# A change to a kernel

A Trainium2 kernel in raw Bass. Each change is traced through the code before it is run; then its result is given, and at the end why.

## The inputs

The reference program's inputs, by name, type and shape:

~~~text
dense_ctx: float32 [512, 16]
ids: int32 [512, 32]
tbl_0: float32 [1250, 32]
tbl_1: float32 [125000, 32]
tbl_2: float32 [125000, 32]
tbl_3: float32 [125000, 32]
tbl_4: float32 [12500, 32]
tbl_5: float32 [12500, 32]
tbl_6: float32 [1250, 32]
tbl_7: float32 [1250, 32]
tbl_8: float32 [125000, 32]
tbl_9: float32 [12500, 32]
tbl_10: float32 [12500, 32]
tbl_11: float32 [125000, 32]
tbl_12: float32 [12500, 32]
tbl_13: float32 [1000, 32]
tbl_14: float32 [125000, 32]
tbl_15: float32 [1000, 32]
tbl_16: float32 [12500, 32]
tbl_17: float32 [125000, 32]
tbl_18: float32 [1000, 32]
tbl_19: float32 [12500, 32]
tbl_20: float32 [1000, 32]
tbl_21: float32 [1000, 32]
tbl_22: float32 [1000, 32]
tbl_23: float32 [1000, 32]
tbl_24: float32 [1250, 32]
tbl_25: float32 [1000, 32]
tbl_26: float32 [1250, 32]
tbl_27: float32 [1000, 32]
tbl_28: float32 [1000, 32]
tbl_29: float32 [1000, 32]
tbl_30: float32 [1250, 32]
tbl_31: float32 [1250, 32]
W_top1: float32 [272, 512]
b_top1: float32 [512]
W_top2: float32 [512, 256]
b_top2: float32 [256]
W_top3: float32 [256, 1]
L0_rec_filter_0: float32 [1, 1024, 128]
L0_rec_filter_1: float32 [1, 4096, 128]
~~~

## The kernel

This version passes the check below. Parts that the changes do not touch are left out, as marked.

~~~python
from contextlib import ExitStack
import numpy as np
import concourse.bass as bass
from concourse import mybir
F32 = mybir.dt.float32
F32R = mybir.dt.float32r
I32 = mybir.dt.int32
U32 = mybir.dt.uint32
ALU = mybir.AluOpType
ACT = mybir.ActivationFunctionType
AX = mybir.AxisListType
B, F, D, N, DENSE = 512, 32, 32, 128, 16
# ... lines 13 to 21 stand in the diff
COLS = TG * P
KP = 5
SH = P // F
BANK = 512
HB = BANK // N
NK = F // HB
RING = 6
SLOTS = 3
BUFS = 3
LASTK = KP - 1
WHOLE = 2
SPLIT = KP - WHOLE
WARM_UP = 22
W1_LOADS = 4
ACT_BANKS = ((0, 1, 3, 5, 6),) * TG
DVE_BANKS = tuple(tuple(k for k in range(NK) if k not in a) for a in ACT_BANKS)
FOLD = F // 4
HALVES = 2
def signals(banks, g, u, k):
    if k < 0:
        g, u, k = (g, u - 1, k + NK) if u else (g.plus(-1), TG - 1, k + NK)
    return g.times(sum(map(len, banks)), sum(map(len, banks[:u])) + sum(x <= k for x in banks[u]))
class Group:
    def __init__(self, i, r):
        self.i, self.r = (i if 0 <= r < SLOTS else i + r // SLOTS), r % SLOTS
    def plus(self, n):
        return Group(self.i, self.r + n)
    def times(self, k, add=0):
        return self.i * (SLOTS * k) + (self.r * k + add)
    def uses(self, k):
        return self.i * k + k
def wait(engine, semaphore, value):
    if not isinstance(value, int) or value > 0:
        engine.wait_ge(semaphore, value)
def over_groups(engine, body):
    body(Group(0, 0), 0)
    body(Group(0, 1), 1)
    loops = (GROUPS - 2) // SLOTS - 1
    with engine.Fori(0, loops) as i:
        for r in range(2, 2 + SLOTS):
            body(Group(i, r), None)
# ... lines 63 to 69 stand in the diff
            return ctx.enter_context(nc.sbuf_tensor(name, shape, dt))
        def sem(name):
            return ctx.enter_context(nc.semaphore(name))
        et = nc.dram_tensor("et_scratch", [2 * F, B * D], F32, kind="Internal").ap()
        ids_sb = sb("ids_sb", [P, TILES], I32)
        idf = sb("idf", [P, TILES])
        neg = sb("neg", [P, TILES])
        bounds_sb = sb("bounds_sb", [P, 3])
        rows = sb("rows", [P, TILES], U32)
        rows_now = sb("rows_now", [P, SLOTS, TG], U32)
        gat = sb("gat", [P, SLOTS, TG * D])
        es = sb("es", [P, SLOTS, TG, F])
        first = sb("first", [P, COLS])
        second = sb("second", [P, KP, COLS])
        z = sb("z", [P, KP, COLS])
        z_hi = sb("z_hi", [P, KP, COLS], F32R)
        z_lo = sb("z_lo", [P, KP, COLS], F32R)
        copy_sb = sb("copy_sb", [P, 2])
        c = sb("c", [P, COLS])
        c_hi = sb("c_hi", [P, SLOTS, COLS], F32R)
        c_lo = sb("c_lo", [P, SLOTS, COLS], F32R)
        w0_sum = sb("w0_sum", [P, KP, N])
        w0_hi = sb("w0_hi", [P, KP, N], F32R)
        w0_lo = sb("w0_lo", [P, KP, N], F32R)
# ... lines 94 to 102 stand in the diff
        dense_x_r = sb("dense_x_r", [STACK, B], F32R)
        dense_w_r = sb("dense_w_r", [STACK, TOP1], F32R)
# ... lines 105 to 110 stand in the diff
        wt2_sb = sb("wt2_sb", [P, TOP1 // P, TOP2])
        bt2_sb = sb("bt2_sb", [P, TOP2 // P])
        wt3_sb = sb("wt3_sb", [P, TOP2 // P])
        y_sb = sb("y_sb", [1, B])
        w1_raw, w0_raw = (prod[:, b, :, :, :].rearrange("p a n t -> p (a n t)").rearrange("p (h n) -> p h n", n=N)
                          for b in range(2))
        w0a_sb = w0_raw[:, 0:KP, :]
        w0b_sb = w0_raw[:, KP:2 * KP, :]
        a1_hi, a1_lo = (x[:, 0:TOP1 // P * HB, :].rearrange("p (k h) n -> p k (h n)", h=HB) for x in (w1_hi, w1_lo))
        a2 = second[:, 0:2, :]
        wt2_hi, wt2_lo = (x[:, 0:2, :].rearrange("p a (k n) -> p (a k) n", n=TOP2) for x in (z_hi, z_lo))
        h1_hi, h1_lo = z_hi[:, 3, :], z_lo[:, 3, :]
        ps_y = ctx.enter_context(nc.psum_tensor("ps_y", [P, RING, BANK], F32))
        ps_c = ctx.enter_context(nc.psum_tensor("ps_c", [P, COLS], F32))
        ps_h1 = ctx.enter_context(nc.psum_tensor("ps_h1", [P, B], F32))
        ids_in = sem("ids_in")
        w0_in = sem("w0_in")
        w1_in = [sem(f"w1_in{n}") for n in range(W1_LOADS)]
        top_in = sem("top_in")
        rows_step = sem("rows_step")
# ... lines 131 to 138 stand in the diff
        gathered = [sem(f"gathered{s}") for s in range(SLOTS)]
        et_written = sem("et_written")
        pairs_in = [sem(f"pairs_in{k}") for k in range(KP)]
        es_ready = sem("es_ready")
        z_ready = sem("z_ready")
        z_hi_ready = sem("z_hi_ready")
        z_lo_ready = sem("z_lo_ready")
        l0_done = sem("l0_done")
        c_ready = sem("c_ready")
        c_hi_ready = sem("c_hi_ready")
        c_lo_ready = sem("c_lo_ready")
        first_c_hi = sem("first_c_hi")
        first_c = sem("first_c")
        first_c_lo = sem("first_c_lo")
        h0_done = sem("h0_done")
        y_ready = sem("y_ready")
        act_scaled = sem("act_scaled")
# ... lines 156 to 163 stand in the diff
        h1_lo_ready = sem("h1_lo_ready")
        last_h1_lo = sem("last_h1_lo")
        top_hi_ready = sem("top_hi_ready")
        top_lo_ready = sem("top_lo_ready")
        a1_hi_ready = sem("a1_hi_ready")
        a1_lo_ready = sem("a1_lo_ready")
        mm_top = sem("mm_top")
        act_top = sem("act_top")
        y_out = sem("y_out")
        block = ctx.enter_context(nc.Block())
        def buffer_of(g, u):
            return (TG * g.r + u) % BUFS
        def before(g, u, n=1):
            return (g, u - n) if u >= n else (g.plus(-1), u + TG - n)
# ... lines 178 to 185 stand in the diff
            sp.dma_start(bounds_sb[:, :], bounds).then_inc(ids_in, 16)
# ... lines 187 to 192 stand in the diff
            def pairs(g):
                cols = g.times(COLS)
                sp.wait_ge(gathered[g.r], g.uses(16 * TG))
                sp.sem_inc(sp_passed, 1)
                for copy in range(2):
                    here = et[copy * F:(copy + 1) * F, bass.ds(cols, COLS)].rearrange("f (b c) -> b f c", b=BT)
                    sp.dma_start(here, gat[:, g.r, :]).then_inc(et_written, 16)
                sp.wait_ge(et_written, g.times(32, 32))
                sp.sem_inc(sp_passed, 1)
                wait(sp, z_ready, g.times(KP))
                sp.sem_inc(sp_passed, 1)
                row = B * D
                lead = et[0:1, bass.ds(cols, COLS)]
                def shifted(rows_on, step):
                    return bass.AP(tensor=lead.tensor, offset=lead.offset + rows_on * row,
                                   ap=[[row, F], [step, SH], [1, COLS]])
                sp.dma_start(first[:, :], shifted(0, 0)).then_inc(pairs_in[0], 16)
                for k in range(KP):
                    sp.dma_start(second[:, k, :], shifted(SH * k, row if k < LASTK else 0)).then_inc(pairs_in[k], 16)
            pairs(Group(0, 0))
            for g in range(1, SLOTS):
                pairs(Group(0, g))
            sp.dma_start(wt1_sb[:, :, :], wt1[0:2 * P, :].rearrange("(k p) n -> p k n", p=P)).then_inc(top_in, 16)
            sp.dma_start(dense_w_sb[:, :], dense_w).then_inc(top_in, 16)
            sp.dma_start(wt2_sb[:, :, :], wt2.rearrange("(k p) n -> p k n", p=P)).then_inc(top_in, 16)
            sp.dma_start(wt3_sb[:, :], wt3).then_inc(top_in, 16)
            sp.dma_start(bt2_sb[:, :], bt2).then_inc(top_in, 16)
            sp.dma_start(dense_x_sb[:, :], dense_x).then_inc(top_in, 16)
            def body(g, number):
                if number is None or number + SLOTS < GROUPS:
                    pairs(g.plus(SLOTS))
            over_groups(sp, body)
            sp.wait_ge(act_top, 3)
            sp.dma_start(y, y_sb[:, :]).then_inc(y_out, 16)
            sp.wait_ge(y_out, 16)
        @block.gpsimd
        def _(pool):
            def gather(g, tiles):
                if 0 in tiles:
                    stage(g)
                for u in tiles:
                    pool.indirect_dma_start(
                        out=gat[:, g.r, u * D:(u + 1) * D], out_offset=None, in_=table,
                        in_offset=bass.IndirectOffsetOnAxis(ap=rows_now[:, g.r, u:u + 1], axis=0),
                    ).then_inc(gathered[g.r], 16)
            def stage(g):
                if not isinstance(g.i, int) or g.i > 0:
                    pool.wait_ge(es_ready, g.times(1, 1 - SLOTS))
                    pool.wait_ge(et_written, g.times(32, 32 * (1 - SLOTS)))
                nc.gpsimd.tensor_copy(rows_now[:, g.r, :], rows[:, bass.ds(g.times(TG), TG)]).then_inc(rows_staged, 1)
                pool.wait_ge(rows_staged, g.times(1, 1))
                pool.sem_inc(pool_passed, 1)
            def split_z(g, k):
                pool.wait_ge(z_hi_ready, g.times(SPLIT, k + 1 - WHOLE))
                wait(pool, l0_done, g.times(1))
                nc.gpsimd.tensor_tensor(z_lo[:, k, :], z[:, k, :], z_hi[:, k, :].bitcast(F32),
                                        ALU.subtract).then_inc(z_lo_ready, 1)
            def multiply(g, k):
                pool.wait_ge(pairs_in[k], g.times(32, 32) if k == 0 else g.times(16, 16))
                if k < WHOLE:
                    wait(pool, l0_done, g.times(1))
                else:
                    wait(pool, z_lo_ready, g.times(SPLIT, k + 1 - KP))
                nc.gpsimd.tensor_tensor(z[:, k, :], first[:, :], second[:, k, :], ALU.mult).then_inc(z_ready, 1)
            def fold(g, u):
                last_bank = 2 * FOLD // HB - 1
                pool.wait_ge(act_scaled, signals(ACT_BANKS, g, u, last_bank))
                pool.wait_ge(dve_scaled, signals(DVE_BANKS, g, u, last_bank))
                buf = buffer_of(g, u)
                low, high = prod[:, buf, 0:FOLD // 2, :, :], prod[:, buf, FOLD // 2:FOLD, :, :]
                nc.gpsimd.tensor_tensor(high, high, low, ALU.add).then_inc(folded, 1)
            pool.wait_ge(rows_step, 5)
            for g in range(SLOTS):
                gather(Group(0, g), range(TG))
            Z_AT_FIRST = {0: ((1, 0), (1, 1), (1, 2)), 1: ((1, 3), (1, 4)), 3: ((2, 0),)}
            Z_LO_AT_FIRST = {1: (2,), 2: (3, 4)}
            Z_AT = {0: ((1, 1), (1, 2), (1, 3)), 1: ((1, 4),), 3: ((2, 0),)}
            Z_LO_AT = {1: (2, 3), 2: (4,)}
            def body(g, number):
                more = number is None or number + 1 < GROUPS
                for u in range(TG):
                    products = (Z_AT_FIRST if number == 0 else Z_AT).get(u, ())
                    splits = (Z_LO_AT_FIRST if number == 0 else Z_LO_AT).get(u, ()) if more else ()
                    for n in range(max(len(products), len(splits))):
                        if n < len(products) and (number is None or number + products[n][0] < GROUPS):
                            multiply(g.plus(products[n][0]), products[n][1])
                        if n < len(splits):
                            split_z(g.plus(1), splits[n])
# ... lines 281 to 293 stand in the diff
            nc.gpsimd.tensor_tensor(h1_lo[:, early], h1[:, early], h1_hi[:, early].bitcast(F32),
                                    ALU.subtract).then_inc(h1_lo_ready, 1)
        @block.scalar
        def _(act):
            def split_z(g, k):
                act.wait_ge(z_ready, g.times(KP, k + 1))
                wait(act, l0_done, g.times(1))
                nc.scalar.activation(z_hi[:, k, :], z[:, k, :], ACT.Copy,
                                     scale=copy_sb[:, 0:1] if k == LASTK else 1.0).then_inc(z_hi_ready, 1)
            def rectify(g, tiles=slice(0, TG), hi_ready=c_hi_ready, ready=c_ready):
                act.wait_ge(l0_done, g.times(1, 1))
                cols = slice(tiles.start * P, tiles.stop * P)
                nc.scalar.activation(c_hi[:, g.r, cols], ps_c[:, cols], ACT.Relu).then_inc(hi_ready, 1)
                wait(act, h0_done, g.times(1))
                nc.scalar.activation(c[:, cols], ps_c[:, cols], ACT.Relu).then_inc(ready, 1)
            def rectify_hi(g):
                act.wait_ge(l0_done, g.times(1, 1))
                nc.scalar.activation(c_hi[:, g.r, :], ps_c[:, :], ACT.Relu).then_inc(c_hi_ready, 1)
            def rectify_whole(g):
# ... lines 313 to 320 stand in the diff
                        act.wait_ge(es_ready, g.times(1, 1))
                    wait(act, reduced, g.times(TG * HALVES, (u + 1 - BUFS) * HALVES))
                act.wait_ge(y_ready, g.times(TG * NK, u * NK + k + 1))
                for j in range(HB):
                    h = HB * k + j
                    last = nc.scalar.activation(prod[:, buffer_of(g, u), h // 2, :, h % 2],
                                                ps_y[:, bank_of(g, u, k), j * N:(j + 1) * N], ACT.Copy,
                                                scale=es[:, g.r, u, h:h + 1])
                last.then_inc(act_scaled, 1)
            for k in range(NK):
                act.wait_ge(w1_in[k * W1_LOADS // NK], 16)
                nc.scalar.activation(w1_hi[:, k * HB:(k + 1) * HB, :], w1_raw[:, k * HB:(k + 1) * HB, :],
                                     ACT.Copy).then_inc(w1_hi_ready, 1)
            for k in range(WHOLE, KP):
                if k == LASTK:
                    act.wait_ge(w0_in, 48)
                split_z(Group(0, 0), k)
            rectify(Group(0, 0), slice(0, 1), first_c_hi, first_c)
            rectify(Group(0, 0), slice(1, TG))
            act.wait_ge(w_ready, 3)
            def body(g, number):
                more = number is None or number + 1 < GROUPS
                for u in range(TG):
                    for k in range(NK):
                        if k in ACT_BANKS[u]:
                            scale(g, u, k)
# ... lines 347 to 365 stand in the diff
                            rectify_whole(g.plus(1))
# ... lines 367 to 376 stand in the diff
                nc.scalar.activation(a1_hi[:, j, :], ps_a1[j], ACT.Relu).then_inc(a1_hi_ready, 1)
            for j in range(TOP2 // P):
# ... lines 379 to 385 stand in the diff
            nc.vector.tensor_copy(idf[:, :], ids_sb[:, :]).then_inc(rows_step, 1)
            dve.wait_ge(rows_step, 1)
            nc.vector.tensor_scalar(neg[:, :], idf[:, :], 0.0, bounds_sb[:, 1:2], ALU.is_lt, ALU.mult).then_inc(rows_step, 1)
            dve.wait_ge(rows_step, 2)
            nc.vector.tensor_tensor(idf[:, :], idf[:, :], neg[:, :], ALU.add).then_inc(rows_step, 1)
            dve.wait_ge(rows_step, 3)
# ... lines 392 to 403 stand in the diff
            nc.vector.tensor_copy(w0_hi[:, :, :], w0_sum[:, :, :]).then_inc(w0_step, 1)
            dve.wait_ge(w0_step, 2)
            nc.vector.tensor_tensor(w0_lo[:, 0:LASTK, :], w0_sum[:, 0:LASTK, :], w0_hi[:, 0:LASTK, :].bitcast(F32),
                                    ALU.subtract).then_inc(w_ready, 1)
            nc.vector.scalar_tensor_tensor(out=w0_lo[:, LASTK, :], in0=w0_hi[:, LASTK, :].bitcast(F32), scalar=copy_sb[:, 1:2],
# ... lines 409 to 415 stand in the diff
            def split_c(g, tiles=slice(0, TG), ready=c_ready, lo_ready=c_lo_ready):
                dve.wait_ge(ready, g.times(1, 1))
                cols = slice(tiles.start * P, tiles.stop * P)
                nc.vector.tensor_tensor(c_lo[:, g.r, cols], c[:, cols], c_hi[:, g.r, cols].bitcast(F32),
                                        ALU.subtract).then_inc(lo_ready, 1)
            def rest_c(g):
                dve.wait_ge(c_hi_ready, g.times(1, 1))
                nc.vector.scalar_tensor_tensor(out=c_lo[:, g.r, :], in0=ps_c[:, :], scalar=0.0, in1=c_hi[:, g.r, :].bitcast(F32),
                                               op0=ALU.max, op1=ALU.subtract).then_inc(c_lo_ready, 1)
# ... lines 425 to 432 stand in the diff
                        dve.wait_ge(es_ready, g.times(1, 1))
                    wait(dve, reduced, g.times(TG * HALVES, (u + 1 - BUFS) * HALVES))
                dve.wait_ge(y_ready, g.times(TG * NK, u * NK + k + 1))
                fields = slice(HB * k, HB * (k + 1))
                pairs = slice(HB // 2 * k, HB // 2 * (k + 1))
                nc.vector.tensor_tensor(
                    prod[:, buffer_of(g, u), pairs, :, :],
                    ps_y[:, bank_of(g, u, k), :].rearrange("p (a n t) -> p a n t", n=N, t=2),
                    es[:, g.r, u, fields].rearrange("p (a t) -> p a t", t=2).unsqueeze(2).to_broadcast([P, HB // 2, N, 2]),
                    ALU.mult).then_inc(dve_scaled, 1)
            def reduce(g, u, half):
                if half == 0:
# ... lines 445 to 458 stand in the diff
                last = nc.vector.tensor_tensor(w1_lo[:, part, :], w1_raw[:, part, :],
                                               w1_hi[:, part, :].bitcast(F32), ALU.subtract)
            last.then_inc(w_ready, 1)
            turn(Group(0, 0))
            for k in range(KP):
                multiply(Group(0, 0), k)
            for k in range(WHOLE, KP):
                dve.wait_ge(z_hi_ready, k + 1 - WHOLE)
                nc.vector.tensor_tensor(z_lo[:, k, :], z[:, k, :], z_hi[:, k, :].bitcast(F32),
                                        ALU.subtract).then_inc(z_lo_ready, 1)
            split_c(Group(0, 0), slice(0, 1), first_c, first_c_lo)
            split_c(Group(0, 0), slice(1, TG))
            sum_h0(Group(0, 0))
            dve.wait_ge(z_lo_ready, SPLIT)
            dve.wait_ge(w_ready, 3)
            def stack_rest(rounded, whole, at, rows):
                dve.wait_ge(top_hi_ready, at)
                nc.vector.tensor_tensor(rounded[rows, :], whole[rows, :], rounded[rows, :].bitcast(F32),
                                        ALU.subtract).then_inc(stacked_rest, 1)
            def body(g, number):
                more = number is None or number + 1 < GROUPS
                for u in range(TG):
# ... lines 481 to 508 stand in the diff
            for j in range(TOP1 // P):
                dve.wait_ge(a1_hi_ready, j + 1)
                nc.vector.scalar_tensor_tensor(out=a1_lo[:, j, :], in0=ps_a1[j], scalar=0.0, in1=a1_hi[:, j, :].bitcast(F32),
                                               op0=ALU.max, op1=ALU.subtract).then_inc(a1_lo_ready, 1)
        @block.tensor
        def _(pe):
            def layer0(g, k):
                if k == 0:
# ... lines 517 to 527 stand in the diff
                nc.tensor.matmul(ps_c[:, :], w0_hi[:, k, :], high, start=(k == 0), stop=False)
                nc.tensor.matmul(ps_c[:, :], w0_lo[:, k, :], high, start=False, stop=False)
                nc.tensor.matmul(ps_c[:, :], w0_hi[:, k, :], low, start=False, stop=False)
            def layer1(g, u, k, number):
                if number is None or number > 0 or NK * u + k >= RING:
                    wait(pe, act_scaled, signals(ACT_BANKS, g, u, k - RING))
                    wait(pe, dve_scaled, signals(DVE_BANKS, g, u, k - RING))
                out = ps_y[:, bank_of(g, u, k), :]
                hi, lo = (x[:, g.r, u * P:(u + 1) * P] for x in (c_hi, c_lo))
                w_hi, w_lo = (x[:, k * HB:(k + 1) * HB, :].rearrange("p h n -> p (h n)") for x in (w1_hi, w1_lo))
                nc.tensor.matmul(out, hi, w_hi, start=True, stop=False)
                nc.tensor.matmul(out, hi, w_lo, start=False, stop=False)
                if number == 0 and u == 0 and k == 0:
                    pe.wait_ge(first_c_lo, 1)
# ... lines 542 to 552 stand in the diff
                nc.tensor.matmul(ps_y[:, 0, :], w0_hi[:, 0, :], w0_hi[:, 0:BANK // N, :].rearrange("p k n -> p (k n)"),
                                 start=True, stop=True)
            for k in range(KP):
                layer0(Group(0, 0), k)
            pe.wait_ge(w_ready, 3)
            Z_USED_AT_FIRST = ((1, 1), (1, 4), (2, 2), (2, 5), (2, 7))
            Z_USED_AT = ((0, 6), (1, 2), (1, 6), (2, 2), (2, 6))
            def body(g, number):
                more = number is None or number + 1 < GROUPS
                z_used_at = Z_USED_AT_FIRST if number == 0 else Z_USED_AT
                for u in range(TG):
                    if number == 0 and u == 0:
                        pe.wait_ge(first_c_hi, 1)
                    elif u == (1 if number == 0 else 0):
                        pe.wait_ge(c_hi_ready, g.times(1, 1))
                    for k in range(NK):
# ... lines 569 to 583 stand in the diff
                nc.tensor.matmul(ps_a1[j], wt1_lo[:, 0, cols], h0_hi[:, :], start=False, stop=False)
                nc.tensor.matmul(ps_a1[j], wt1_hi[:, 0, cols], h0_lo[:, :], start=False, stop=False)
# ... lines 586 to 591 stand in the diff
                add_h1(j, early, wt1_lo, h1_hi, False)
# ... lines 593 to 604 stand in the diff
                add_h1(j, late, wt1_lo, h1_hi, False)
# ... lines 606 to 611 stand in the diff
                    cols = slice(j * P, (j + 1) * P)
                    nc.tensor.matmul(ps_a2[j], wt2_hi[:, k, cols], a1_hi[:, k, :], start=(k == 0), stop=False)
                    nc.tensor.matmul(ps_a2[j], wt2_lo[:, k, cols], a1_hi[:, k, :], start=False, stop=False)
                pe.wait_ge(a1_lo_ready, k + 1)
                for j in range(TOP2 // P):
                    last = nc.tensor.matmul(ps_a2[j], wt2_hi[:, k, j * P:(j + 1) * P], a1_lo[:, k, :],
                                            start=False, stop=(k == TOP1 // P - 1))
                    if k == TOP1 // P - 1:
# ... lines 620 to 626 stand in the diff
    w = w1.reshape(NK, HB, N, N).transpose(2, 0, 1, 3)
    out = np.empty((N, NK, HB * N), w1.dtype)
    for k in range(NK):
        bank = w[:, k]
        if k in DVE_BANKS[0]:
            bank = bank.reshape(N, HB // 2, 2, N).transpose(0, 1, 3, 2)
        out[:, k] = bank.reshape(N, HB * N)
    return out.reshape(N, F, N)
def pair_rows():
    a = np.full((F, SH, KP), F * F)
    b = np.full((F, SH, KP), F * F)
    for k in range(KP):
        for s in range(SH):
# ... lines 640 to 642 left out
            for h in range(F):
                m = (h + dist) % F
                if dist < F // 2 or (dist == F // 2 and h < F // 2):
                    a[h, s, k] = F * h + m
                    if dist:
                        b[h, s, k] = F * m + h
    return a.reshape(P, KP), b.reshape(P, KP)
def stacked(rows, last):
    out = np.zeros((STACK, rows.shape[1]), np.float32)
    for at in (0, 32, 64):
        out[at:at + DENSE] = rows
    for at in (0, 64):
        out[at + DENSE] = last
    return out
def kernel(**inputs):
    import concourse.bacc as bacc
    from concourse.bass_utils import run_bass_kernel_spmd
    x = {name: np.asarray(a) for name, a in inputs.items()}
    tables = [x[f"tbl_{f}"] for f in range(F)]
    counts = np.array([t.shape[0] for t in tables])
    bases = np.cumsum(counts) - counts
# ... lines 664 to 672 stand in the diff
        "w0a": w0[rows_a],
        "w0b": w0[rows_b],
        "w1": filters_by_bank(x["L0_rec_filter_1"][0]),
        "wt1": x["W_top1"],
        "wt2": x["W_top2"],
        "bt2": np.ascontiguousarray(x["b_top2"].reshape(TOP2 // P, P).T),
        "wt3": np.ascontiguousarray(x["W_top3"].reshape(TOP2 // P, P).T),
    }
    nc = bacc.Bacc("TRN2", target_bir_lowering=False, num_devices=1)
    args = [nc.dram_tensor(n, a.shape, mybir.dt.from_np(a.dtype), kind="ExternalInput").ap() for n, a in arrays.items()]
    y = nc.dram_tensor("y", (1, B), F32, kind="ExternalOutput").ap()
    tower(nc, *args, y)
    r = run_bass_kernel_spmd(nc, [arrays], core_ids=[0])
    return r.results[0]["y"].reshape(B, 1)
~~~

## The check

Each version is built for the chip and then run in the instruction-level simulator with its race detector on. The run must end, and the outputs must be finite and agree with the reference within bounds. A version can fail by a data race, a semaphore race, a deadlock, NaN or inf, wrong values, a read of memory that it has not written, or a refusal by the build. The simulator fills memory that was never written with NaN and refuses most reads of bytes that still belong to an earlier tile.

## Change 1, to the kernel above

~~~diff
--- before.py
+++ after.py
@@ -13,9 +13,10 @@
 TOP1, TOP2 = 512, 256
 STACK = 64 + DENSE + 1
 TOP_LOADS = 6
-KEEP_WARM = 10
 P = 128
 BT = P // D
+GB = 16
+DT = P // GB
 TILES = B // BT
 TG = 4
 GROUPS = TILES // TG
@@ -63,7 +64,7 @@
     for g in range(2 + SLOTS * loops, GROUPS):
         body(Group(g // SLOTS, g % SLOTS), g)
 LAST = Group((GROUPS - 1) // SLOTS, (GROUPS - 1) % SLOTS)
-def tower(nc, ids, bounds, copy_of, table, dense_x, dense_w, w0a, w0b, w1, wt1, wt2, bt2, wt3, y):
+def tower(nc, ids, bounds, copy_of, ones_of_b, table, dense_x, dense_w, w0a, w0b, w1, wt1, wt2, bt2, wt3, y):
     ctx = ExitStack()
     with ctx:
         def sb(name, shape, dt=F32):
@@ -94,9 +95,10 @@
         w1_hi = sb("w1_hi", [P, F, N], F32R)
         w1_lo = sb("w1_lo", [P, F, N], F32R)
         prod = sb("prod", [P, BUFS, F // 2, N, 2])
-        csum = sb("csum", [P, N, 2])
-        c1 = sb("c1", [P, 2, N])
-        ones_b = sb("ones_b", [P, BT])
+        csum = sb("csum", [P, SLOTS, N, TG])
+        c1_parts = sb("c1_parts", [P, N, TG])
+        c1 = sb("c1", [P, SLOTS, N])
+        ones_b = sb("ones_b", [P, GB])
         h0 = sb("h0", [P, B])
         dense_x_sb = sb("dense_x_sb", [STACK, B])
         dense_w_sb = sb("dense_w_sb", [STACK, TOP1])
@@ -105,6 +107,7 @@
         h0_hi = sb("h0_hi", [P, B], F32R)
         h0_lo = sb("h0_lo", [P, B], F32R)
         h1 = sb("h1", [P, B])
+        c1_end = sb("c1_end", [P, TG, N])
         wt1_sb = sb("wt1_sb", [P, 2, TOP1])
         wt1_hi = sb("wt1_hi", [P, 2, TOP1], F32R)
         wt1_lo = sb("wt1_lo", [P, 2, TOP1], F32R)
@@ -131,8 +134,7 @@
         w_ready = sem("w_ready")
         w1_hi_ready = sem("w1_hi_ready")
         w0_step = sem("w0_step")
-        ones_zeroed = sem("ones_zeroed")
-        csum_zeroed = sem("csum_zeroed")
+        ones_in = sem("ones_in")
         rows_staged = sem("rows_staged")
         pool_passed = sem("pool_passed")
         sp_passed = sem("sp_passed")
@@ -156,8 +158,10 @@
         dve_scaled = sem("dve_scaled")
         folded = sem("folded")
         reduced = sem("reduced")
+        parts_rectified = sem("parts_rectified")
         c1_ready = sem("c1_ready")
         h1_done = sem("h1_done")
+        end_rectified = sem("end_rectified")
         h1_hi_ready = sem("h1_hi_ready")
         h1_ready = sem("h1_ready")
         stacked_rest = sem("stacked_rest")
@@ -178,8 +182,8 @@
         def bank_of(g, u, k):
             return (NK * (TG * g.r + u) + k) % RING
         free = [ps_y[:, bank_of(LAST, TG - 1, k), :] for k in range(NK - RING, NK)]
-        ps_a1, ps_a2 = free[:TOP1 // P], free[TOP1 // P:]
-        early, late = slice(0, BT * (TILES - 2)), slice(BT * (TILES - 2), B)
+        ps_a1, ps_a2, ps_out = [ps_c[:, :]] + free[:3], free[3:5], free[5]
+        early, late = slice(0, GB * (GROUPS - 1)), slice(GB * (GROUPS - 1), B)
         @block.sync
         def _(sp):
             sp.dma_start(ids_sb[:, :], ids).then_inc(ids_in, 16)
@@ -187,6 +191,7 @@
             sp.dma_start(w0a_sb, w0a).then_inc(w0_in, 16)
             sp.dma_start(w0b_sb, w0b).then_inc(w0_in, 16)
             sp.dma_start(copy_sb[:, :], copy_of).then_inc(w0_in, 16)
+            sp.dma_start(ones_b[:, :], ones_of_b).then_inc(ones_in, 16)
             for n in range(W1_LOADS):
                 fields = slice(n * F // W1_LOADS, (n + 1) * F // W1_LOADS)
                 sp.dma_start(w1_raw[:, fields, :], w1[:, fields, :]).then_inc(w1_in[n], 16)
@@ -281,13 +286,12 @@
                     if u >= 2 and (number is None or number + SLOTS < GROUPS):
                         gather(g.plus(SLOTS), ((0, 1), (2, 3))[u - 2])
                     fold(g, u)
-                    if number == GROUPS - 1:
-                        for n in ((0,), (1,), (2,), ())[u]:
-                            low, whole, high = remainders[n]
-                            pool.wait_ge(top_hi_ready, (1, 2, 5)[n])
-                            nc.gpsimd.tensor_tensor(low, whole, high.bitcast(F32), ALU.subtract).then_inc(top_lo_ready, 1)
-            remainders = ((wt2_lo, wt2_sb[:, :, :], wt2_hi), (wt1_lo[:, :, :], wt1_sb[:, :, :], wt1_hi[:, :, :]),
-                          (h0_lo[:, :], h0[:, :], h0_hi[:, :]))
+                    if number == GROUPS - 1 and u < 3:
+                        low, whole, high, rounded = remainders[u]
+                        pool.wait_ge(top_hi_ready, rounded)
+                        nc.gpsimd.tensor_tensor(low, whole, high.bitcast(F32), ALU.subtract).then_inc(top_lo_ready, 1)
+            remainders = ((wt1_lo[:, :, :], wt1_sb[:, :, :], wt1_hi[:, :, :], 1), (wt2_lo, wt2_sb[:, :, :], wt2_hi, 4),
+                          (h0_lo[:, :], h0[:, :], h0_hi[:, :], 5))
             over_groups(pool, body)
             pool.wait_ge(h1_ready, 1)
             pool.wait_ge(h1_hi_ready, 1)
@@ -313,8 +317,15 @@
                 act.wait_ge(c_lo_ready, g.times(1, 1))
                 act.wait_ge(h0_done, g.times(1))
                 nc.scalar.activation(c[:, :], ps_c[:, :], ACT.Relu).then_inc(c_ready, 1)
+            def rectify_parts(g):
+                act.wait_ge(reduced, g.times(TG * HALVES, TG * HALVES))
+                wait(act, c1_ready, g.times(1))
+                nc.scalar.activation(c1_parts[:, :, :], csum[:, g.r, :, :], ACT.Relu).then_inc(parts_rectified, 1)
             def round_top(out, whole):
                 nc.scalar.activation(out, whole, ACT.Copy).then_inc(top_hi_ready, 1)
+            def rectify_end(u):
+                act.wait_ge(reduced, LAST.times(TG * HALVES, (u + 1) * HALVES))
+                nc.scalar.activation(c1_end[:, u, :], csum[:, LAST.r, :, u], ACT.Relu).then_inc(end_rectified, 1)
             def scale(g, u, k):
                 if k == ACT_BANKS[u][0]:
                     if u == 0:
@@ -347,19 +358,23 @@
                         for (n, chunk), at in (Z_HI_AT_FIRST if number == 0 else Z_HI_AT).items():
                             if at == (u, k) and (number is None or number + n < GROUPS):
                                 split_z(g.plus(n), chunk)
+                        if (u, k) == (1, 6) and number != 0:
+                            rectify_parts(g.plus(-1))
                         if number == GROUPS - 1 and (u, k) == (0, 4):
                             act.wait_ge(top_in, TOP_LOADS * 16)
                             act.wait_ge(l0_done, GROUPS)
+                            round_top(wt1_hi[:, :, :], wt1_sb[:, :, :])
+                        if number == GROUPS - 1 and (u, k) == (0, 7):
+                            round_top(dense_x_r[:, :], dense_x_sb[:, :])
+                        if number == GROUPS - 1 and (u, k) == (1, 2):
+                            round_top(dense_w_r[:, :], dense_w_sb[:, :])
+                        if number == GROUPS - 1 and (u, k) == (1, 4):
                             round_top(wt2_hi, wt2_sb[:, :, :])
-                        if number == GROUPS - 1 and (u, k) == (1, 1):
-                            round_top(wt1_hi[:, :, :], wt1_sb[:, :, :])
-                        if number == GROUPS - 1 and (u, k) == (1, 5):
-                            round_top(dense_x_r[:, :], dense_x_sb[:, :])
                         if number == GROUPS - 1 and (u, k) == (2, 1):
-                            round_top(dense_w_r[:, :], dense_w_sb[:, :])
-                        if number == GROUPS - 1 and (u, k) == (2, 4):
                             act.wait_ge(h0_done, GROUPS)
                             round_top(h0_hi[:, :], h0[:, :])
+                        if number == GROUPS - 1 and (u, k) in ((2, 7), (3, 5)):
+                            rectify_end(u - 2)
                         if more and (u, k) == (3, 1):
                             rectify_hi(g.plus(1))
                         if more and (u, k) == (3, 6):
@@ -367,10 +382,12 @@
             Z_HI_AT_FIRST = {(1, 2): (0, 7), (1, 3): (1, 1), (1, 4): (1, 5)}
             Z_HI_AT = {(1, 2): (0, 4), (1, 3): (0, 6), (1, 4): (1, 5)}
             over_groups(act, body)
-            act.wait_ge(h1_done, TILES - 2)
+            act.wait_ge(h1_done, GROUPS - 1)
             nc.scalar.activation(h1_hi[:, early], ps_h1[:, early], ACT.Copy).then_inc(h1_hi_ready, 1)
             nc.scalar.activation(h1[:, early], ps_h1[:, early], ACT.Copy).then_inc(h1_ready, 1)
-            act.wait_ge(h1_done, TILES)
+            rectify_end(2)
+            rectify_end(3)
+            act.wait_ge(h1_done, GROUPS)
             nc.scalar.activation(h1_hi[:, late], ps_h1[:, late], ACT.Copy).then_inc(h1_hi_ready, 1)
             for j in range(TOP1 // P):
                 act.wait_ge(mm_top, j + 1)
@@ -379,7 +396,7 @@
                 act.wait_ge(mm_top, 5 + j)
                 nc.scalar.activation(a2[:, j, :], ps_a2[j], ACT.Relu, bias=bt2_sb[:, j:j + 1]).then_inc(act_top, 1)
             act.wait_ge(mm_top, 7)
-            nc.scalar.activation(y_sb[:, :], ps_c[0:1, :], ACT.Copy).then_inc(act_top, 1)
+            nc.scalar.activation(y_sb[:, :], ps_out[0:1, :], ACT.Copy).then_inc(act_top, 1)
         @block.vector
         def _(dve):
             dve.wait_ge(ids_in, 32)
@@ -392,12 +409,6 @@
             nc.vector.tensor_scalar(neg[:, :], idf[:, :], 0.0, bounds_sb[:, 0:1], ALU.max, ALU.min).then_inc(rows_step, 1)
             dve.wait_ge(rows_step, 4)
             nc.vector.tensor_scalar(rows[:, :], neg[:, :], bounds_sb[:, 2:3], None, ALU.add).then_inc(rows_step, 1)
-            nc.vector.memset(csum[:, :, :], 0.0).then_inc(csum_zeroed, 1)
-            dve.wait_ge(csum_zeroed, 1)
-            nc.vector.memset(ones_b[:, :], 0.0).then_inc(ones_zeroed, 1)
-            dve.wait_ge(ones_zeroed, 1)
-            for b in range(BT):
-                nc.vector.memset(ones_b[b * D:(b + 1) * D, b:b + 1], 1.0).then_inc(ones_zeroed, 1)
             dve.wait_ge(w0_in, 48)
             nc.vector.tensor_tensor(w0_sum[:, :, :], w0a_sb, w0b_sb, ALU.add).then_inc(w0_step, 1)
             dve.wait_ge(w0_step, 1)
@@ -409,7 +420,7 @@
                                            in1=w0_sum[:, LASTK, :], op0=ALU.mult, op1=ALU.add).then_inc(w_ready, 1)
             def turn(g):
                 dve.wait_ge(gathered[g.r], g.uses(16 * TG))
-                nc.vector.transpose(es[:, g.r, :, :].rearrange("p u f -> p (u f)"), gat[:, g.r, :]).then_inc(es_ready, 1)
+                nc.vector.transpose(es[:, g.r, :, :], gat[:, g.r, :].rearrange("p (u o d) -> p o u d", u=TG, d=DT)).then_inc(es_ready, 1)
             def multiply(g, k):
                 dve.wait_ge(pairs_in[k], g.times(32, 32) if k == 0 else g.times(16, 16))
                 nc.vector.tensor_tensor(z[:, k, :], first[:, :], second[:, k, :], ALU.mult).then_inc(z_ready, 1)
@@ -425,8 +436,8 @@
             def sum_h0(g):
                 dve.wait_ge(c_ready, g.times(1, 1))
                 nc.vector.tensor_reduce(
-                    h0[:, bass.ds(g.times(TG * BT), TG * BT)], c[:, :].rearrange("p (t d) -> p t d", d=D),
-                    AX.X, ALU.add).then_inc(h0_done, 1)
+                    h0[:, bass.ds(g.times(GB), GB)], c[:, :].rearrange("p (o b d) -> p b o d", b=GB, d=DT),
+                    AX.XY, ALU.add).then_inc(h0_done, 1)
             def scale(g, u, k):
                 if k == DVE_BANKS[u][0]:
                     if u == 0:
@@ -445,14 +456,12 @@
                     dve.wait_ge(folded, g.times(TG, u + 1))
                     dve.wait_ge(act_scaled, signals(ACT_BANKS, g, u, NK - 1))
                     dve.wait_ge(dve_scaled, signals(DVE_BANKS, g, u, NK - 1))
-                    wait(dve, c1_ready, g.times(TG, u))
                 maps = slice(half * N // HALVES, (half + 1) * N // HALVES)
-                nc.vector.tensor_reduce(csum[:, maps, 0], prod[:, buffer_of(g, u), FOLD // 2:F // 2, maps, :].rearrange("p a n t -> p n a t"),
+                nc.vector.tensor_reduce(csum[:, g.r, maps, u], prod[:, buffer_of(g, u), FOLD // 2:F // 2, maps, :].rearrange("p a n t -> p n a t"),
                                         AX.XY, ALU.add).then_inc(reduced, 1)
-            def rectify(g, u):
-                dve.wait_ge(reduced, g.times(TG * HALVES, (u + 1) * HALVES))
-                wait(dve, h1_done, g.times(TG, u - 1))
-                nc.vector.tensor_reduce(c1[:, u % 2, :], csum[:, :, :], AX.X, ALU.max).then_inc(c1_ready, 1)
+            def add_parts(g):
+                dve.wait_ge(parts_rectified, g.times(1, 1))
+                nc.vector.tensor_reduce(c1[:, g.r, :], c1_parts[:, :, :], AX.X, ALU.add).then_inc(c1_ready, 1)
             for k in range(NK):
                 dve.wait_ge(w1_hi_ready, k + 1)
                 part = slice(k * HB, (k + 1) * HB)
@@ -481,28 +490,32 @@
                     for k in range(NK):
                         if k in DVE_BANKS[u]:
                             scale(g, u, k)
-                        if k == 2 and not (number == 0 and u < 2):
+                        closing = number == GROUPS - 1 and u == 3
+                        if k == 2 and closing:
+                            reduce(g, 2, 0)
+                        elif k == 2 and not (number == 0 and u < 2):
                             reduce(*before(g, u, 2), 1)
-                        if k == 4 and not (number == 0 and u < 2):
-                            rectify(*before(g, u, 2))
-                        if k == 6 and not (number == 0 and u == 0):
+                        if (u, k) == (2, 4) and number != 0:
+                            add_parts(g.plus(-1))
+                        if k == 6 and closing:
+                            reduce(g, 2, 1)
+                        elif k == 6 and not (number == 0 and u == 0):
                             reduce(*before(g, u), 0)
+                        if number == GROUPS - 1 and (u, k) == (2, 7):
+                            reduce(g, 1, 1)
                         if number != 0 and (u, k) == (0, 4):
                             sum_h0(g)
+                        if number == GROUPS - 1 and (u, k) == (1, 3):
+                            stack_rest(dense_x_r, dense_x_sb, 2, slice(32, 32 + DENSE))
                         if number == GROUPS - 1 and (u, k) == (2, 3):
-                            stack_rest(dense_x_r, dense_x_sb, 3, slice(32, 32 + DENSE))
-                        if number == GROUPS - 1 and (u, k) == (3, 1):
-                            stack_rest(dense_w_r, dense_w_sb, 4, slice(64, STACK))
+                            stack_rest(dense_w_r, dense_w_sb, 3, slice(64, STACK))
                         if more and (u, k) == (2, 3):
                             turn(g.plus(1))
                         if more and (u, k) == (3, 3):
                             rest_c(g.plus(1))
             over_groups(dve, body)
-            reduce(LAST, TG - 2, 1)
-            rectify(LAST, TG - 2)
             for half in range(HALVES):
                 reduce(LAST, TG - 1, half)
-            rectify(LAST, TG - 1)
             dve.wait_ge(h1_hi_ready, 2)
             nc.vector.tensor_tensor(h1_lo[:, late], ps_h1[:, late], h1_hi[:, late].bitcast(F32),
                                     ALU.subtract).then_inc(last_h1_lo, 1)
@@ -517,11 +530,11 @@
                     wait(pe, c_ready, g.times(1))
                 if k < WHOLE:
                     pe.wait_ge(z_ready, g.times(KP, k + 1))
-                    nc.tensor.matmul(ps_c[:, :], w0_sum[:, k, :], z[:, k, :].rearrange("p (b u d) -> p u b d", u=TG, b=BT),
+                    nc.tensor.matmul(ps_c[:, :], w0_sum[:, k, :], z[:, k, :].rearrange("p (b o d) -> p o b d", b=GB, d=DT),
                                      start=(k == 0), stop=False)
                     return
                 pe.wait_ge(z_lo_ready, g.times(SPLIT, k + 1 - WHOLE))
-                high, low = (x[:, k, :].rearrange("p (b u d) -> p u b d", u=TG, b=BT) for x in (z_hi, z_lo))
+                high, low = (x[:, k, :].rearrange("p (b o d) -> p o b d", b=GB, d=DT) for x in (z_hi, z_lo))
                 if k == LASTK:
                     nc.tensor.matmul(ps_c[:, :], w0_lo[:, k, :], low, start=False, stop=True).then_inc(l0_done, 1)
                     return
@@ -542,11 +555,11 @@
                 elif k == 0 and u == (1 if number == 0 else 0):
                     pe.wait_ge(c_lo_ready, g.times(1, 1))
                 nc.tensor.matmul(out, lo, w_hi, start=False, stop=True).then_inc(y_ready, 1)
-            def sum_h1(g, u):
-                pe.wait_ge(c1_ready, g.times(TG, u + 1))
-                nc.tensor.matmul(ps_h1[:, bass.ds(g.times(TG * BT, u * BT), BT)], c1[:, u % 2, :], ones_b[:, :],
+            def sum_h1(g):
+                pe.wait_ge(c1_ready, g.times(1, 1))
+                nc.tensor.matmul(ps_h1[:, bass.ds(g.times(GB), GB)], c1[:, g.r, :], ones_b[:, :],
                                  start=True, stop=True).then_inc(h1_done, 1)
-            pe.wait_ge(ones_zeroed, 1 + BT)
+            pe.wait_ge(ones_in, 16)
             pe.wait_ge(w_ready, 2)
             pe.wait_ge(es_ready, 1)
             for n in range(WARM_UP):
@@ -569,15 +582,14 @@
                         layer1(g, u, k, number)
                         if more and (u, k) in z_used_at:
                             layer0(g.plus(1), z_used_at.index((u, k)))
-                        if k == 3 and not (number == 0 and u < 3):
-                            sum_h1(*before(g, u, 3))
-            over_groups(pe, body)
-            sum_h1(LAST, TG - 3)
-            pe.wait_ge(top_lo_ready, 3)
-            pe.wait_ge(stacked_rest, 2)
-            for j in range(TOP1 // P):
-                pe.wait_ge(act_scaled, signals(ACT_BANKS, LAST, TG - 1, NK - RING + j))
-                pe.wait_ge(dve_scaled, signals(DVE_BANKS, LAST, TG - 1, NK - RING + j))
+                        if (u, k) == (3, 3) and number != 0:
+                            sum_h1(g.plus(-1))
+                        if number == GROUPS - 1 and (u, k) == (3, 5):
+                            pe.wait_ge(c_ready, GROUPS)
+                            pe.wait_ge(top_lo_ready, 3)
+                            pe.wait_ge(stacked_rest, 2)
+                            top_start(0)
+            def top_start(j):
                 cols = slice(j * P, (j + 1) * P)
                 nc.tensor.matmul(ps_a1[j], dense_w_r[:, cols], dense_x_r[:, :], start=True, stop=False)
                 nc.tensor.matmul(ps_a1[j], wt1_hi[:, 0, cols], h0_hi[:, :], start=False, stop=False)
@@ -586,6 +598,16 @@
             def add_h1(j, columns, weights, values, stop):
                 return nc.tensor.matmul(ps_a1[j][:, columns], weights[:, 1, j * P:(j + 1) * P], values[:, columns],
                                         start=False, stop=stop)
+            def sum_end(u):
+                pe.wait_ge(end_rectified, u + 1)
+                return nc.tensor.matmul(ps_h1[:, late], c1_end[:, u, :], ones_b[:, :], start=(u == 0), stop=(u == TG - 1))
+            over_groups(pe, body)
+            for j in range(1, TOP1 // P):
+                pe.wait_ge(act_scaled, signals(ACT_BANKS, LAST, TG - 1, NK - RING + j - 1))
+                pe.wait_ge(dve_scaled, signals(DVE_BANKS, LAST, TG - 1, NK - RING + j - 1))
+                top_start(j)
+            sum_end(0)
+            sum_end(1)
             pe.wait_ge(h1_hi_ready, 1)
             for j in range(TOP1 // P):
                 add_h1(j, early, wt1_hi, h1_hi, False)
@@ -593,12 +615,8 @@
             pe.wait_ge(h1_lo_ready, 1)
             for j in range(TOP1 // P):
                 add_h1(j, early, wt1_hi, h1_lo, False)
-            pe.wait_ge(act_scaled, signals(ACT_BANKS, LAST, TG - 1, 6))
-            for n in range(KEEP_WARM):
-                nc.tensor.matmul(ps_a2[0], wt1_hi[:, 0, 0:P], wt1_hi[:, 1, :], start=True, stop=True)
-            sum_h1(LAST, TG - 2)
-            sum_h1(LAST, TG - 1)
-            pe.wait_ge(dve_scaled, signals(DVE_BANKS, LAST, TG - 1, NK - 1))
+            sum_end(2)
+            sum_end(3).then_inc(h1_done, 1)
             pe.wait_ge(h1_hi_ready, 2)
             for j in range(TOP1 // P):
                 add_h1(j, late, wt1_hi, h1_hi, False)
@@ -606,6 +624,8 @@
             pe.wait_ge(last_h1_lo, 1)
             for j in range(TOP1 // P):
                 add_h1(j, late, wt1_hi, h1_lo, True).then_inc(mm_top, 1)
+            pe.wait_ge(act_scaled, signals(ACT_BANKS, LAST, TG - 1, NK - 1))
+            pe.wait_ge(dve_scaled, signals(DVE_BANKS, LAST, TG - 1, NK - 1))
             for k in range(TOP1 // P):
                 pe.wait_ge(a1_hi_ready, k + 1)
                 for j in range(TOP2 // P):
@@ -620,7 +640,7 @@
                         last.then_inc(mm_top, 1)
             for k in range(TOP2 // P):
                 pe.wait_ge(act_top, k + 1)
-                last = nc.tensor.matmul(ps_c[0:1, :], wt3_sb[:, k:k + 1], a2[:, k, :],
+                last = nc.tensor.matmul(ps_out[0:1, :], wt3_sb[:, k:k + 1], a2[:, k, :],
                                         start=(k == 0), stop=(k == TOP2 // P - 1))
             last.then_inc(mm_top, 1)
 def filters_by_bank(w1):
@@ -664,9 +684,10 @@
     rows_a, rows_b = pair_rows()
     w0 = np.concatenate([x["L0_rec_filter_0"][0], np.zeros((1, N), np.float32)])
     arrays = {
-        "ids": np.ascontiguousarray(x["ids"].reshape(TILES, BT, F).transpose(1, 2, 0).reshape(P, TILES)),
+        "ids": np.ascontiguousarray(x["ids"].reshape(GROUPS, BT, TG, F).transpose(1, 3, 0, 2).reshape(P, TILES)),
         "bounds": np.tile(np.stack([counts - 1, counts, bases], 1).astype(np.float32), (BT, 1)),
         "copy_of": np.tile(np.array([[0, 0], [1, 0], [0, -1], [0, 0]], np.float32), (F, 1)),
+        "ones_of_b": np.kron(np.eye(GB, dtype=np.float32), np.ones((DT, 1), np.float32)),
         "table": np.concatenate(tables),
         "dense_x": stacked(x["dense_ctx"].T, np.ones((1, B), np.float32)),
         "dense_w": stacked(x["W_top1"][2 * P:], x["b_top1"][None, :]),
~~~

### Trace

1. Hunks in order.
- Constants: `KEEP_WARM` goes; `GB = 16`, `DT = 8`.
- New input `ones_of_b`.
- SBUF: `csum` [P,3,128,4], `c1_parts` [P,128,4], `c1` [P,3,128], `ones_b` [P,16], `c1_end` [P,4,128].
- Semaphores: `ones_in`, `parts_rectified`, `end_rectified` added; the zeroing ones go.
- PSUM: `ps_a1` = `ps_c` plus three ring banks, `ps_a2` two, `ps_out` one; `early` = 0:496, `late` = 496:512.
- SP loads `ones_b`. Pool reorders remainders.
- ACT gets `rectify_parts`, `rectify_end`, a new order of `round_top`.
- DVE: memsets go, new transpose view, `sum_h0` view, `add_parts`, reordered last reductions.
- PE: new layer-0 views, one `sum_h1` per group, `top_start(0)` in the last body, `sum_end`.
- Host: `ids` order and `ones_of_b`.

2. Is the new data layout consistent? `ids` is now (group, bt, u), so b = 16g + 4bt + u. Gather column is 32u + 8o + d. The transpose view "p (u o d) -> p o u d" makes block o hold 32 columns (u,d), so `es` tile o has partition 32bt + 8u + d, hence p // 8 is the batch row. `np.kron(eye(16), ones(8,1))` sums exactly those. `et` columns are bt·128 + u·32 + d, so "p (b o d) -> p o b d" with b=16, d=8 gives tile o the same (b,d) order. `sum_h0` sums o and d for each b. The layout agrees. The input and output views of the transpose have different ranks but 128 elements each; whether the builder objects is not shown.

3. Does the rectifier still come before the sum? `reduce` writes `csum[:, g.r, maps, u]` for each o; `rectify_parts` applies Relu, `add_parts` sums over o, and the ones matmul sums d. The old code used a max with a zero column. Same arithmetic.

4. Are the reductions complete when read? For group g−1: (2, half 1) at body g (0,2), (3, half 0) at (0,6), (3, half 1) at (1,2). ACT waits `reduced` ≥ 8g at (1,6), DVE reads at (2,4) after `parts_rectified`. No cycle, since DVE (1,2) needs nothing from ACT (1,6). All four columns of a slot are written first, so the missing memset exposes no unwritten byte.

5. Reuse of slots. `csum` slot g.r is rewritten by group g only after DVE passed `add_parts(g-3)`, which waited for ACT's read. `c1_parts` is guarded by `wait(act, c1_ready, g.times(1))`. `c1[:, g.r]` is read by PE for g−3 in body g−2 at (3,3); DVE rewrites it in body g+1 at (2,4), after waits on `y_ready` from later matmuls, and the Trainium skill's TensorE page states that matmuls complete in program order. Ordered.

6. Last group, number 31, LAST = Group(10,1). DVE order: (0,half 1) at (2,2), (1,0) at (2,6), (1,1) at (2,7), (2,0) at (3,2), (2,1) at (3,6), then tile 3 after the body. Counts on `reduced` stay in tile order. `rectify_end(0)` at ACT (2,7) needs tile 0 and `rectify_end(1)` at (3,5) needs tile 1; both have been issued by DVE (2,7). Tile 2 needs `folded` for u=2; Pool's u=1 remainder waits `top_hi_ready` 4 from ACT (1,4). No cycle.

7. `top_hi_ready` order: wt1, dense_x, dense_w, wt2, h0 = 1..5. Pool waits 1, 4, 5; DVE waits 2 and 3. These match the new order.

8. `top_start(0)` writes `ps_c` at PE (3,5). `c_ready` ≥ 32 comes after `rectify_whole`, which itself waited `c_lo_ready`, so both readers of `ps_c` are finished. `top_lo_ready` 3 and `stacked_rest` 2 do not depend on later PE work. `top_start` is defined before `over_groups(pe, body)` runs. Fine.

9. Ring banks: (8·7 + k) % 6 for k=2..7 is 4,5,0,1,2,3. `top_start(j)` for j=1..3 waits on k=2,3,4, the right banks. `ps_a2` and `ps_out` (k=5,6,7) follow the waits on NK−1. Closed.

10. Now `ps_h1`: [P,512] fp32 is 2 KiB, one bank. ACT after its body: `act.wait_ge(h1_done, GROUPS - 1)`, then two Copies of `ps_h1[:, early]`, incrementing `h1_hi_ready` and `h1_ready`. PE: after the `top_start` loop, `sum_end(0)` and `sum_end(1)` write `ps_h1[:, late]`, and only after them comes `pe.wait_ge(h1_hi_ready, 1)`. What orders the two?
- `h1_done` reaches 31 by `sum_h1` at (3,3) of group 31; `sum_end(0)` and `sum_end(1)` increment nothing, so ACT does not wait for them.
- `sum_end(1)` waits `end_rectified` ≥ 2, issued by ACT at (3,5), before the early Copies. The `top_start` waits on `act_scaled` go only to k=3, also before them.
So PE writes and ACT reads the same bank in all quadrants with no order between them. The bytes are disjoint (0:496 against 496:512), but the skill's PSUM page says a different address in the same bank and quadrant still collides, and that bank-level guarding is required.

11. Did the old code have this order? There the last `sum_h1` calls stood after `pe.wait_ge(h1_lo_ready, 1)`, and Pool made that increment after `h1_ready` and `h1_hi_ready`. The move dropped that order for two matmuls. `sum_end(2)` and `sum_end(3)` keep it.

12. Is the value affected otherwise? `sum_end(0)` with `start=True` clears bits over the bank, not data, and early columns are never accumulated again. Late ones accumulate u=0..3 with no other start in that bank. ACT's late read waits `h1_done` 32. Values are right if the bank access does not collide.

13. Weighing. Layout, counts, slot reuse and progress close. One fault remains: `ps_h1` is written by `sum_end(0)`/`sum_end(1)` while ACT may be copying its early columns. In time, PE has layer1 (3,7) and three `top_start` calls to run first, so an actual overlap may be rare, but no semaphore excludes it. The forecast is an unordered PSUM bank access; the main doubt is whether disjoint columns are reported.

Verdict before the run: it fails with a data race (chance of passing: 36 in 100).

### Result

The version failed with a data race.

~~~text
PsumBankConflict: PSUM bank conflict (core 0): PE WRITE(ps_h1) and the earlier Activation READ(ps_h1) both use PSUM bank 7, partitions 0-31, and nothing orders them: the earlier instruction is Activation instruction #2770 and engine PE is only synchronized with Activation instructions through #2759.
Prior Instruction I-2048 : ACT Activation out=[dt.float32@h1_set:[[512, 128], [1, 496]]] in=[dt.float32@ps_h1_set:[[512, 128], [1, 496]], 0, 1, 0] func=ActivationFunctionType.Copy  update:S[h1_ready]++1
Current Instruction I-4570 :  PE Matmult wait:S[end_rectified]>=1 out=[dt.float32@ps_h1_set+496:[[512, 128], [1, 16]]] in=[dt.float32@ones_b_set:[[16, 128], [1, 16]], dt.float32@c1_end_set:[[512, 128], [1, 128]]] start_tensor_calc=True stop_tensor_calc=False tile_size=(128, 128) tile_position=(0, 0) 
~~~

## Trying a fix

Step 10 found this fault: I-4570 is `sum_end(0)` writing `ps_h1` from column 496, and I-2048 is the early Copy that increments `h1_ready`, Activation #2770, past PE's #2759. Both early Copies must finish first; waiting for both semaphores before `sum_end(0)` covers `sum_end(1)` too.

~~~diff
--- before.py
+++ after.py
@@ -607,7 +607,8 @@
                 pe.wait_ge(dve_scaled, signals(DVE_BANKS, LAST, TG - 1, NK - RING + j - 1))
                 top_start(j)
+            pe.wait_ge(h1_hi_ready, 1)
+            pe.wait_ge(h1_ready, 1)
             sum_end(0)
             sum_end(1)
-            pe.wait_ge(h1_hi_ready, 1)
             for j in range(TOP1 // P):
                 add_h1(j, early, wt1_hi, h1_hi, False)
~~~

The two waits put both ACT reads of bank 7 before every `sum_end`. They cannot close a cycle: the early Copies need only `h1_done` 31, reached by `sum_h1` in the last body, and PE's three `top_start` calls precede them. The second `h1_hi_ready` increment still follows `sum_end(3)`, so the counts stay ordered. The remaining risk is a fault after this point that the stop hid, such as the bank hand-overs or the values. Chance of passing: 85 in 100.

The patched version passed the check.

The run confirms that the order closes the reported fault and that no other fault stops the check; the patched version was not run on a chip. The try said that the early Copies need only `h1_done` 31. They also stand behind ACT's last `scale` calls and `rectify_end(1)` in its queue, but the waits of those need only PE work issued before the two new waits, so there is still no cycle. The three `top_start` calls after the last body precede the two waits in PE's queue; nothing orders them before the Copies.

The patch cures the fault. It gives up the overlap of the first two `sum_end` calls with the early Copies. The early `add_h1` calls that use `h1_hi` now also stand behind `h1_ready`, so they can no longer overlap the second Copy. `sum_end(2)` and `sum_end(3)` were already ordered through `h1_lo_ready`.

## Why change 1 failed

The deciding rule is the PSUM page of the Trainium skill: two engines that access one bank and quadrant at the same time collide even at disjoint columns. Before the change, the last two `sum_h1` calls stood behind `pe.wait_ge(h1_lo_ready, 1)`, and Pool made that increment only after both early Copies.

On a chip an actual overlap would raise `PSUM_COLLISION` and could spoil the copied values; whether the timing meets there is not run.

The trace in hindsight. Steps 10 and 11 decided it, and both hold.

The result settles the doubt in step 13: disjoint columns are reported. Step 2 left open whether the builder takes transpose views of different ranks; the simulator ran this program, so the build accepted them. The patched version keeps those views and the rest of the change, and its values agree with the reference. Step 8 rested on `rectify_whole`, whose wait on `c_lo_ready` and read of `ps_c` stand in the diff's context lines.

To carry over. When a change moves one engine's access to a PSUM bank ahead of a wait, find what still orders it against every other engine's access to that bank and 32-partition quadrant, whatever the columns. A wait on the new operand's producer proves it only if that producer is ordered after the other access; here `rectify_end(0)` and `rectify_end(1)` come before the early Copies.
